# A change to a kernel

A Trainium2 kernel in raw Bass. Each change is traced through the code before it is run; then its result is given, and at the end why.

## The inputs

From the reference program:

~~~python
kernel_name = 'mk_adj_ffn_d1_adj_r2_70d53b'
~~~

The reference program's inputs, by name, type and shape:

~~~text
x: float32 [16, 512, 128]
adj: float32 [16, 512, 512]
L0_gnn_w_se: float32 [3, 128]
L0_gnn_b_se: float32 [3]
L0_gnn_conv1_w: float32 [128, 128, 1]
L0_gnn_bn1_g: float32 [128]
L0_gnn_bn1_b: float32 [128]
L0_gnn_bn1_m: float32 [128]
L0_gnn_bn1_v: float32 [128]
L0_gnn_conv2_w: float32 [128, 128, 17]
L0_gnn_bn2_g: float32 [128]
L0_gnn_bn2_b: float32 [128]
L0_gnn_bn2_m: float32 [128]
L0_gnn_bn2_v: float32 [128]
L0_gnn_w_msg: float32 [128, 128]
L0_gnn_b_msg: float32 [128]
L0_gnn_w_ih: float32 [384, 256]
L0_gnn_b_ih: float32 [384]
L0_gnn_w_hh: float32 [384, 128]
L0_gnn_b_hh: float32 [384]
L0_ffn_gamma: float32 [128]
L0_ffn_beta: float32 [128]
L0_ffn_Wr: float32 [128, 8]
L0_ffn_br: float32 [8]
L0_ffn_W1: float32 [8, 128, 256]
L0_ffn_b1: float32 [8, 256]
L0_ffn_W2: float32 [8, 256, 128]
L0_ffn_b2: float32 [8, 128]
~~~

## The kernel

This version passes the check below. Parts that the changes do not touch are left out, as marked.

~~~python
from contextlib import ExitStack
import numpy as np
import concourse.bass as bass
from concourse import mybir
F32 = mybir.dt.float32
F32R = mybir.dt.float32r
U32 = mybir.dt.uint32
I32 = mybir.dt.int32
ALU = mybir.AluOpType
ACT = mybir.ActivationFunctionType
AX = mybir.AxisListType
P = 128
# ... lines 13 to 16 left out
TAPS = 17
# ... lines 18 to 20 left out
EXPERTS = 8
HALVES = 2
TOP = 2
EPS = 1e-5
TILE = 256
TT = TILE // P
SLOTS = 4
FIRST = 4
RING = 2 * SLOTS
# ... lines 30 to 41 left out
R_W = P
# ... lines 43 to 45 left out
CONV_A = 3
# ... lines 47 to 54 left out
W2 = W1 + 16
BLOCKS = W2 + 16
WCOLS = BLOCKS * P
HALF = NODES // 2
PADDED = NODES + 2 * PAD
(V_G1, V_G2, V_V1, V_V2, V_B1, V_B2, V_M1, V_M2, V_IH, V_HH, V_GAMMA, V_BETA, V_SE, V_EB1, V_BR, V_BM,
 V_WR, V_EB2) = (0, 1, 2, 3, 4, 5, 6, 7, 8, 11, 14, 15, 16, 17, 33, 33 + EXPERTS, 34 + EXPERTS, 34 + 2 * EXPERTS)
VCOLS = V_EB2 + EXPERTS
# ... lines 63 to 72 left out
C_STEP = C_TID + NT
C_TRI8 = C_STEP + LAST
# ... lines 75 to 81 stand in the diff
DENSE_BUFFERS = 3
ROOT_STEPS = 3
# ... lines 84 to 114 left out
def gnn_moe(nc, x, adj_t, weights, vectors, consts, pads, routed, w_all, out):
# ... lines 116 to 118 left out
    with ExitStack() as ctx:
        def sb(name, shape, dt=F32):
            return ctx.enter_context(nc.sbuf_tensor(name, shape, dt))
        def bank(name):
            return ctx.enter_context(nc.psum_tensor(name, [P, 512], F32))
        def sem(name):
            return ctx.enter_context(nc.semaphore(name))
        with ExitStack() as early:
            def once(name, shape, dt=F32):
                return early.enter_context(nc.sbuf_tensor(name, shape, dt))
# ... lines 129 to 134 stand in the diff
        w_t = [sb(f"w_t{i}", [P, XCOLS], F32R) for i in range(RING)]
        yT = [sb(f"yT{i}", [P, TILE]) for i in range(2)]
        y_t = [sb(f"y_t{i}", [P, TT, P]) for i in range(RING)]
# ... lines 138 to 149 stand in the diff
        vec = sb("vec", [P, VCOLS])
        dv = sb("dv", [P, 10])
        cst = sb("cst", [P, CCOLS])
# ... lines 153 to 240 left out
        G0, G1, G2, H0, H1, Y, C2, M = (bank(n) for n in ("G0", "G1", "G2", "H0", "H1", "Y", "C2", "M"))
        DIST = (G2, G1, G0, M)
        LOGITS, RANKS, COUNTS = C2[:, 0:32], C2[:, 32:64], C2[:, 64:64 + EXPERTS]
        XT, HID, YO = (H1, G2), (H0, G0), (Y, G1)
        w_loaded, w_hi_done, w_lo_done = (
            {name: sem(f"{what}_{name}") for name in parts} for what in ("w_loaded", "w_hi", "w_lo"))
        vec_loaded, cst_loaded = sem("vec_loaded"), sem("cst_loaded")
# ... lines 248 to 255 stand in the diff
            sem, ("x_ln_loaded", "x_res_loaded", "adj_loaded", "out_set", "rows_out"))
        pe_xnT, pe_xT, pe_conv1, pe_s, pe_msg, pe_router, pe_dist, pe_rank, pe_conv2, pe_msgT = map(
            sem, ("pe_xnT", "pe_xT", "pe_conv1", "pe_s", "pe_msg", "pe_router", "pe_dist", "pe_rank",
                  "pe_conv2", "pe_msgT"))
        pe_conv_s = sem("pe_conv_s")
        pe_nmp, pe_r, pe_z, pe_hn, pe_n, pe_outT = map(sem, ("pe_nmp", "pe_r", "pe_z", "pe_hn", "pe_n", "pe_outT"))
        xnT_f32, xlT_f32, h1_f32, s_f32, msg_f32, msg_done, gap_tanh, uv_hi, exp_done = map(
            sem, ("xnT_f32", "xlT_f32", "h1_f32", "s_f32", "msg_f32", "msg_done", "gap_tanh", "uv_hi", "exp_done"))
        both_f32, xc_hi, nmp_hi, r_tanh, z_tanh, gh_f32, n_tanh = map(
            sem, ("both_f32", "xc_hi", "nmp_hi", "r_tanh", "z_tanh", "gh_f32", "n_tanh"))
        ln1_step, xl_ready, ln2_step, nb_done, xn_ready, x1_ready, rstd = map(
            sem, ("ln1_step", "xl_ready", "ln2_step", "nb_done", "xn_ready", "x1_ready", "rstd"))
        xlT_hi, xlT_split, odd_hi, odd_split = map(sem, ("xlT_hi", "xlT_split", "odd_hi", "odd_split"))
        rt_step, uv_split, a_prod, xc_pre, xc_split = map(
            sem, ("rt_step", "uv_split", "a_prod", "xc_pre", "xc_split"))
# ... lines 271 to 276 stand in the diff
        w_in = [sem(f"w_in{i}") for i in range(RING)]
        pe_xtT, xT_hi, xT_split, pe_h, gelu_done, pe_y, yT_done, pe_yT, own_step, own_done, y_done, added = map(
            sem, ("pe_xtT", "xT_hi", "xT_split", "pe_h", "gelu_done", "pe_y", "yT_done", "pe_yT", "own_step",
                  "own_done", "y_done", "added"))
# ... lines 281 to 284 left out
        def is_graph(g, n):
            return isinstance(g, int) and g == n
        def flat(tile):
            return tile[:, :, :].rearrange("p t d -> p (t d)")
        def tile_of(g, j):
            n = SLOTS * (g - FIRST) + j
            return n, n % RING, 16 * (n // RING + 1)
# ... lines 292 to 295 left out
        def last_items():
# ... lines 297 to 299 left out
            while n < STREAMED + LAST or k < len(dense):
                if n < STREAMED + LAST:
                    yield m, n, n % RING, 16 * (n // RING + 1)
                    m, n = m + 1, n + 1
                if n > STREAMED + SPACED or n == STREAMED + LAST:
                    for entry in dense[k:k + 1 + n % 2]:
# ... lines 306 to 311 stand in the diff
        def is_tile(item):
            return len(item) == 4
        def last_of_load(k):
            return max(item[0] for item in items if not is_tile(item) and item[4] == k)
# ... lines 316 to 324 left out
        def _(sp):
            def load(name):
                first, blocks, raw = parts[name]
                sp.dma_start(raw, weights[:, first * P:(first + blocks) * P]).then_inc(w_loaded[name], 16)
            sp.dma_start(x_ln[:], x_v[0]).then_inc(x_ln_loaded, 16)
            sp.dma_start(vec[:], vectors).then_inc(vec_loaded, 16)
            sp.dma_start(cst[:], consts).then_inc(cst_loaded, 16)
            for name in ("first", "conv_a", "conv_b"):
                load(name)
            sp.dma_start(adj[:], adj_v[0]).then_inc(adj_loaded, 16)
            load("gates")
# ... lines 336 to 343 stand in the diff
                sp.dma_start(xt[j][:], routed[bass.ds(at, TILE), :].rearrange("(t p) c -> p t c", p=P)).then_inc(
                    xt_in[j], 16)
                sp.dma_start(w_t[j][:].bitcast(F32), w_all[bass.ds(e, 1), :, :].rearrange("e p h -> p (e h)")).then_inc(
# ... lines 347 to 351 left out
            def dense_loads(k):
                if k >= DENSE_BUFFERS:
                    sp.wait_ge(pe_y, last_of_load(k - DENSE_BUFFERS) + 1)
                    sp.wait_ge(yT_done, last_of_load(k - DENSE_BUFFERS) + 1)
                e = DENSE_LOADS[k][0]
                sp.dma_start(wd[k % DENSE_BUFFERS][:].bitcast(F32), w_all[e, :, :]).then_inc(
                    wd_in[k % DENSE_BUFFERS], 16)
            def iteration(g, tail, more, moe):
                d = g - 1
                def next_loads(j):
                    n, slot, loads = tile_of(g + 1, j)
# ... lines 363 to 371 stand in the diff
                        sp.dma_start(out_v[d], x1[:]).then_inc(out_set, 16)
# ... lines 373 to 377 left out
                    sp.dma_start(x_ln[:], x_v[g + 2]).then_inc(x_ln_loaded, 16)
# ... lines 379 to 384 stand in the diff
                if FIRST - 1 <= g < GRAPHS - 1:
# ... lines 386 to 396 left out
            for e in range(EXPERTS):
                at = sp.value_load(t_pad[0:1, e:e + 1], min_val=e * REGION, max_val=e * REGION + TOKENS)
                sp.dma_start(routed[bass.ds(at, TILE), :], pads[0:TILE, :]).then_inc(pads_stored, 16)
# ... lines 400 to 421 left out
        def _(pe):
# ... lines 423 to 427 left out
            def transposes(psum, tile):
                for t in range(NT):
                    last = pe.transpose(psum[:, t * P:(t + 1) * P], tile[:, t * P:(t + 1) * P], ident)
                return last
            def row_transposes(psum, tile, blocks):
                for t in range(blocks):
                    last = pe.transpose(psum[:, t * P:(t + 1) * P], tile[:, t, 0:P], ident)
                return last
            def conv_sum(a, b):
                for i in range(a, b):
                    w = CONV_S + i if i < TAPS_B else CONV_A + i
                    last = product(C2[:, 0:HALF], w, cv_h[:, 2, i:i + HALF], cv_l[:, 2, i:i + HALF],
# ... lines 440 to 442 left out
            def conv_diff(a, b):
                for k in range(a, b):
                    h, i = divmod(k, TAPS_A)
                    last = product(C2[:, h * HALF:(h + 1) * HALF], CONV_A + k, cv_h[:, h, i:i + HALF],
                                   cv_l[:, h, i:i + HALF], start=(i == 0), stop=(k in (TAPS_A - 1, TAPS - 1)))
                if b == TAPS:
                    last.then_inc(pe_conv2, 1)
# ... lines 450 to 456 left out
            def hidden_products(psum, w, x_h, x_l):
                for h in range(HALVES):
# ... lines 459 to 461 left out
                    last = pe.matmul(half, w[:, (2 + h) * P:(3 + h) * P], x_h, start=False, stop=True)
                last.then_inc(pe_h, 1)
            def hidden(n, j, loads, m=None):
                m = n if m is None else m
                pe.wait_ge(xT_split, n + 1)
                pe.wait_ge(w_in[j], loads)
                if m > 0:
                    pe.wait_ge(gelu_done, m if m <= STREAMED else m - 1)
                hidden_products(HID[bank_set(m)], w_t[j], xT_h[n % 2][:], xT_l[n % 2][:])
            def dense_hidden(m, q, e, u, k):
                pe.wait_ge(xd_split, q + 1)
                pe.wait_ge(wd_in[k % DENSE_BUFFERS], 16 * (k // DENSE_BUFFERS + 1))
                pe.wait_ge(gelu_done, m - 1)
# ... lines 475 to 486 stand in the diff
                for t in range(TT):
                    last = pe.transpose(YO[bank_set(m)][:, TILE + t * P:TILE + (t + 1) * P],
                                        yT[m % 2][:, t * P:(t + 1) * P], ident)
                last.then_inc(pe_yT, 1)
            def first(g):
# ... lines 492 to 502 left out
            def iteration(g, tail, more, moe):
# ... lines 504 to 511 left out
                def tile_b(j):
                    if moe:
                        second(tile_of(g, j)[0], w_t[tile_of(g, j)[1]])
                if is_graph(g, 1):
                    pe.wait_ge(w1_loaded, 16)
                    for n in range(16):
# ... lines 518 to 523 stand in the diff
                    pe.wait_ge(w_lo_done["conv_a"], 1)
                pe.wait_ge(odd_split, g + 1)
                if tail:
# ... lines 527 to 536 left out
                if is_graph(g, 0):
                    pe.wait_ge(w_lo_done["conv_b"], 1)
                pe.wait_ge(both_f32, g + 1)
                pe.wait_ge(diff_split, g + 1)
# ... lines 541 to 548 stand in the diff
                if tail:
                    pe.wait_ge(x1_ready, d + 1)
                dist(2)
# ... lines 552 to 560 stand in the diff
                    row_transposes(G0, row, NT).then_inc(pe_xnT, 1)
                if is_graph(g, 0):
# ... lines 563 to 573 left out
                if tail:
                    pe.wait_ge(xnT_f32, d + 1)
                    pe.wait_ge(xc_pre, g + 1)
                    for t in range(NT):
                        last = pe.matmul(LOGITS[:, t * EXPERTS:(t + 1) * EXPERTS], xnT[:, t * P:(t + 1) * P], wr_g[:],
# ... lines 579 to 581 left out
                for j in range(NT):
                    pe.wait_ge(a_prod, NT * g + j + 1)
                    last = pe.matmul(G0[:], msg_t[:, j, :], ex[:, j, :], start=(j == 0), stop=(j == NT - 1))
# ... lines 585 to 616 left out
            pe.wait_ge(w_lo_done["first"], 1)
            first(0)
            head(0)
            run(iteration)
            g = GRAPHS - 1
            back(STREAMED - 1)
# ... lines 623 to 638 stand in the diff
                if 0 <= i - 1:
                    back(items[i - 1][0])
# ... lines 641 to 646 left out
                if i == AT_ROUTE:
                    pe.wait_ge(xnT_f32, g + 1)
                    for t in range(NT):
                        last = pe.matmul(M[:, t * EXPERTS:(t + 1) * EXPERTS], xnT[:, t * P:(t + 1) * P], wr_g[:],
                                         start=True, stop=True)
                    last.then_inc(pe_router, 1)
        @block.scalar
        def _(act):
            def w_hi_part(name):
                first, blocks, raw = parts[name]
# ... lines 657 to 660 left out
                nc.scalar.copy(w_hi[:, first * P:(first + blocks) * P], raw).then_inc(w_hi_done[name], 1)
            def turned(n, s=0, before=None):
                act.wait_ge(pe_xtT, n + 1)
                if n >= 2:
                    act.wait_ge(pe_h, n - 1 if before is None else before + 1)
                nc.scalar.copy(xT_h[n % 2][:], XT[s][:, 0:TILE]).then_inc(xT_hi, 1)
# ... lines 667 to 677 stand in the diff
                    act.wait_ge(pe_yT, m - 1)
                nc.scalar.activation(yT[m % 2][:], YO[bank_set(m)][:, 0:TILE], ACT.Identity,
                                     bias=w[:, X_B2:X_B2 + 1].bitcast(F32)).then_inc(yT_done, 1)
            def normalized_rows(d):
# ... lines 682 to 686 left out
                for t in range(NT):
                    last = nc.scalar.activation(row[:, t, 0:P], x1_of(d)[:, t, :], ACT.Identity, scale=rs[:, t:t + 1],
                                                bias=nb[:, t:t + 1])
                last.then_inc(xn_ready, 1)
# ... lines 691 to 693 left out
            def turned_hi(graph):
                act.wait_ge(pe_xT, graph + 1)
                nc.scalar.copy(xlT_h[:], M[:]).then_inc(xlT_hi, 1)
            def first(g):
# ... lines 698 to 702 left out
            def iteration(g, tail, more, moe):
                d = g - 1
                def tile_turned(j):
                    if (moe and (j < SLOTS or more)) or (g == FIRST - 1 and j == SLOTS):
                        turned(tile_of(g, j)[0])
                def tile_gelu(j):
                    if moe:
# ... lines 710 to 715 stand in the diff
                        results(n, w_t[n % RING])
                act.wait_ge(pe_s, g + 1)
                nc.scalar.activation(s_f[0:64, :], G2[0:64, :], ACT.Identity, bias=vec[0:64, V_SE:V_SE + 1])
                nc.scalar.activation(s_f[64:P, :], G2[64:P, :], ACT.Square,
                                     bias=vec[64:P, V_SE:V_SE + 1]).then_inc(s_f32, 1)
# ... lines 721 to 724 left out
                nc.scalar.copy(v_s[96:P, :], s_f[96:P, :]).then_inc(uv_hi, 1)
# ... lines 726 to 728 left out
                nc.scalar.activation(msg_f, G1[:], ACT.Relu, bias=vec[:, V_BM:V_BM + 1]).then_inc(msg_f32, 1)
# ... lines 730 to 732 left out
                nc.scalar.copy(xlT[:], M[:]).then_inc(xlT_f32, 1)
# ... lines 734 to 742 left out
                nc.scalar.copy(flat(msg_t), M[:]).then_inc(msg_done, 1)
                for j in range(NT):
                    act.wait_ge(pe_dist, NT * g + j + 1)
                    nc.scalar.activation(ex[:, j, :], DIST[j][:], ACT.Exp, scale=2.0).then_inc(exp_done, 1)
                if is_graph(g, 0):
# ... lines 748 to 753 stand in the diff
                    normalized_rows(d)
                tile_results(1)
                if tail:
                    act.wait_ge(pe_xnT, d + 1)
                    nc.scalar.copy(xnT[:], G0[:]).then_inc(xnT_f32, 1)
# ... lines 759 to 783 left out
                nc.scalar.activation(nn[:], tr[:], ACT.Tanh, bias=vec[:, V_IH + 2:V_IH + 3]).then_inc(n_tanh, 1)
# ... lines 785 to 790 left out
            act.wait_ge(dv_step, 6)
            first(0)
# ... lines 793 to 807 stand in the diff
                if i >= 0:
                    item = items[i]
                    results(item[0], w_t[item[2]] if is_tile(item) else wd[item[4] % DENSE_BUFFERS])
                if i == AT_SUM + 2:
                    normalized_rows(d)
                if i == AT_NORM:
                    act.wait_ge(pe_xnT, d + 1)
                    act.wait_ge(xd_split, DENSE - 1)
                    nc.scalar.copy(xnT[:], C2[:]).then_inc(xnT_f32, 1)
# ... lines 817 to 819 left out
        def _(pool):
            def w_lo_part(name):
                first, blocks, raw = parts[name]
# ... lines 823 to 896 left out
        def _(dve):
            def w_lo_part(name):
                first, blocks, raw = parts[name]
# ... lines 900 to 911 left out
            def over(ap, axis, shape):
                return ap.unsqueeze(axis).broadcast_to(shape)
            def carry_wait():
                nc.vector.memset(spare[:], 0.0)
            def statistics(src, which, step, g, scale, bias):
                for t in range(NT):
                    last = nc.vector.bn_stats(st[:, which, t, :], src[:, t, :])
# ... lines 919 to 921 left out
                for t in range(NT):
                    last = nc.vector.bn_aggr(mv[:, which, t, :], st[:, which, t, :])
# ... lines 924 to 927 left out
            def roots(g, a, b):
                first = (2 + 3 * ROOT_STEPS) * g
# ... lines 930 to 957 left out
            def normalize_x(graph):
                if graph == 0:
                    dve.wait_ge(rstd, 1)
                for t in range(NT):
                    last = nc.vector.tensor_scalar(xl[:, t, :], x_ln[:, t, :], mv[:, 1, t, 0:1],
                                                   rs[:, NT + t:NT + t + 1], ALU.subtract, ALU.mult)
                last.then_inc(xl_ready, 1)
            def split_lo(graph):
                dve.wait_ge(xlT_hi, graph + 1)
                nc.vector.tensor_tensor(xlT_l[:], M[:], xlT_h[:].bitcast(F32), ALU.subtract).then_inc(xlT_split, 1)
            def router_steps(d):
# ... lines 969 to 974 left out
                def choose(logits=LOGITS):
                    dve.wait_ge(pe_router, d + 1)
                    step(nc.vector.tensor_tensor(lg[:], logits.rearrange("p (t e) -> p t e", t=NT),
                                                 over(br_b[:], 1, [P, NT, EXPERTS]), ALU.add))
                    carry_wait()
                    for t in range(NT):
                        last = nc.vector.max(top[:, t, :], lg[:, t, :])
# ... lines 982 to 987 stand in the diff
                    step(nc.vector.tensor_copy(pick[:], top_i[:, :, 0:2]))
                    hots = hot[:, :, :, :].rearrange("p t k e -> p (t k) e")
                    picks = pick[:, :, :].rearrange("p t k -> p (t k)")
                    step(nc.vector.tensor_tensor(hots, over(cst[:, C_IOTA:C_IOTA + EXPERTS], 1, [P, NT * 2, EXPERTS]),
                                                 over(picks, 2, [P, NT * 2, EXPERTS]), ALU.is_equal))
# ... lines 993 to 1010 left out
                def place():
# ... lines 1012 to 1025 left out
                    step(nc.vector.tensor_tensor(hot_w[:], hot[:], over(RANKS.rearrange("p (t e) -> p t e", t=NT), 2,
                                                                        [P, NT, 2, EXPERTS]), ALU.mult))
                    step(nc.vector.tensor_reduce(at_f[:].rearrange("p t k -> p (t k)"),
# ... lines 1029 to 1035 stand in the diff
                done = [0]
                every = tiles == LAST
                def step(instruction, wait=True, beside=None):
                    done[0] += 1
                    instruction.then_inc(tab_step, 1)
                    if wait:
                        if beside:
                            next(beside, None)
                        dve.wait_ge(tab_step, first + done[0])
                def count():
                    step(nc.vector.tensor_scalar(t_c[:], COUNTS[0:1, :], float(TILE - 1) if every else 0.0, None,
                                                 ALU.add), wait=False)
                def tables(beside):
                    done[0] = 1
                    dve.wait_ge(tab_step, first + 1)
# ... lines 1051 to 1093 left out
                stack(v_s, s_f, C_DV, 96, P).then_inc(uv_split, 1)
            def tile_lo(n, s=0):
# ... lines 1096 to 1109 stand in the diff
            def weigh(n, m=None):
                m = n if m is None else m
                y = y_t[n % RING][:] if n < STREAMED else y_last[n - STREAMED]
# ... lines 1113 to 1119 stand in the diff
                    dve.wait_ge(rt_step, router_first(ROUTED + q + 1))
                else:
                    dve.wait_ge(y_done, before + 1)
                dve.wait_ge(pe_yT, m + 1)
                for i in range(TT):
                    t = u * TT + i
                    last = nc.vector.scalar_tensor_tensor(
                        out=x1_d[q][:, t, :], in0=YO[bank_set(m)][:, TILE + i * P:TILE + (i + 1) * P],
                        scalar=w_d[q][:, t, e:e + 1], in1=x1_d[q][:, t, :], op0=ALU.mult, op1=ALU.add)
                last.then_inc(y_done, 1)
            def dense_split(q):
# ... lines 1131 to 1133 left out
                nc.vector.tensor_tensor(xd_l[q][:], xnT[:], xd_h[q][:].bitcast(F32), ALU.subtract).then_inc(xd_split, 1)
# ... lines 1135 to 1145 left out
            def shift(d):
                nc.vector.scalar_tensor_tensor(out=nb[:], in0=mv[:, 0, :, 0], scalar=-1.0, in1=rs[:, 0:NT],
                                               op0=ALU.mult, op1=ALU.mult).then_inc(nb_done, 1)
            def first(g):
                dve.wait_ge(h1_f32, g + 1)
                split(h1[:, 1:PADDED:2], cv_h[:, 2, :], cv_l[:, 2, :], odd_hi, odd_split, g)
            def differences(g):
                nc.vector.tensor_tensor(diff[:, 0, :], h1[:, 0:PADDED:2], h1[:, 1:PADDED:2], ALU.subtract)
                nc.vector.tensor_tensor(diff[:, 1, :], h1[:, 2:PADDED + 2:2], h1[:, 1:PADDED:2],
                                    ALU.subtract).then_inc(diff_f32, 1)
                dve.wait_ge(diff_f32, g + 1)
                split(diff[:], cv_h[:, 0:2, :], cv_l[:, 0:2, :], diff_hi, diff_split, g)
# ... lines 1158 to 1185 stand in the diff
                def tile_weigh(j):
# ... lines 1187 to 1192 stand in the diff
                    residual_sum(d, G0)
                tile_own(0)
# ... lines 1195 to 1205 left out
                    normalize_x(g + 1)
                dve.wait_ge(adj_loaded, 16 * g + 16)
# ... lines 1208 to 1213 stand in the diff
                dve.wait_ge(xlT_f32, g + 1)
                if tail:
# ... lines 1216 to 1219 left out
                dve.wait_ge(pe_conv2, g + 1)
                dve.wait_ge(xc_base, g + 1)
# ... lines 1222 to 1227 stand in the diff
                nc.vector.scalar_tensor_tensor(out=xc_l[:], in0=xc[:], scalar=0.0, in1=xc_h[:].bitcast(F32),
# ... lines 1229 to 1234 stand in the diff
                if more and not is_graph(g, GRAPHS - 2):
                    statistics_x(g + 2)
                dve.wait_ge(nmp_hi, g + 1)
                nc.vector.tensor_tensor(nm_l, G0[:], nm_h.bitcast(F32), ALU.subtract).then_inc(nmp_split, 1)
# ... lines 1239 to 1246 left out
                nc.vector.scalar_tensor_tensor(out=tr[:], in0=tr[:], scalar=1.0, in1=gh[:], op0=ALU.add,
                                               op1=ALU.mult).then_inc(gate_step, 1)
# ... lines 1249 to 1251 left out
                nc.vector.scalar_tensor_tensor(out=gr[:], in0=tz[:], scalar=1.0, in1=xlT[:], op0=ALU.add,
                                               op1=ALU.mult).then_inc(gru_step, 1)
                if more:
                    first(g + 1)
# ... lines 1256 to 1261 stand in the diff
                dve.wait_ge(n_tanh, g + 1)
                nc.vector.scalar_tensor_tensor(out=tz[:], in0=tz[:], scalar=-1.0, in1=nn[:], op0=ALU.add,
                                               op1=ALU.mult).then_inc(gru_step, 1)
                dve.wait_ge(gru_step, 3 * g + 2)
                nc.vector.tensor_tensor(gr[:], gr[:], tz[:], ALU.subtract).then_inc(gru_step, 1)
# ... lines 1267 to 1313 left out
            nc.vector.tensor_copy(pre[:, NT, :], cst[:, C_START:C_START + EXPERTS])
            dve.wait_ge(pe_br, 1)
            nc.vector.tensor_tensor(br_b[:], H0[:, 16:16 + EXPERTS], vec[:, V_BR:V_BR + EXPERTS],
                                    ALU.add).then_inc(br_set, 1)
# ... lines 1318 to 1332 stand in the diff
                        weigh(item[1], item[0])
                    else:
                        half = (item[1], item[3])
                        dense_weigh(*item, sums.get(half))
# ... lines 1337 to 1342 left out
                if i == AT_NORM + 1:
# ... lines 1344 to 1349 stand in the diff
    import concourse.bacc as bacc
    from concourse.bass_utils import run_bass_kernel_spmd
    a = {k: np.asarray(v) for k, v in inputs.items()}
    g = {k.removeprefix("L0_gnn_"): v for k, v in a.items()}
# ... lines 1354 to 1402 left out
    w_all = nc.dram_tensor("w_all", (EXPERTS, P, XCOLS), F32, kind="Internal").ap()
# ... lines 1404 to 1407 left out
~~~

## The check

Each version is built for the chip and then run in the instruction-level simulator with its race detector on. The run must end, and the outputs must be finite and agree with the reference within bounds. A version can fail by a data race, a semaphore race, a deadlock, NaN or inf, wrong values, a read of memory that it has not written, or a refusal by the build. The simulator fills memory that was never written with NaN and refuses most reads of bytes that still belong to an earlier tile.

## Change 1, to the kernel above

~~~diff
--- before.py
+++ after.py
@@ -75,7 +75,8 @@
 C_OH = C_TRI8 + EXPERTS * EXPERTS
 CCOLS = C_OH + EXPERTS * EXPERTS
 X_W2 = 4 * P
-X_B1 = X_W2 + 2 * P
+X_W2_LO = X_W2 + 2 * P
+X_B1 = X_W2_LO + 2 * P
 X_B2 = X_B1 + HALVES
 X_OH = X_B2 + 1
 XCOLS = X_B1 + 16
@@ -129,6 +130,7 @@
             w_raw = once("w_raw", [P, (3 + TAPS + TAPS_B) * P])
             gates_raw = once("gates_raw", [P, 9 * P])
             w1_raw = once("w1_raw", [P, 16 * P])
+            w2_raw = once("w2_raw", [P, 16 * P])
             w_s = once("w_s", [P, EXPERTS, XCOLS], F32R)
             beta_b = once("beta_b", [P, P])
         xt = [sb(f"xt{i}", [P, TT, ROW]) for i in range(RING)]
@@ -138,12 +140,13 @@
         xT_h = [sb(f"xT_h{i}", [P, TILE], F32R) for i in range(2)]
         xT_l = [sb(f"xT_l{i}", [P, TILE], F32R) for i in range(2)]
         ge = [sb(f"ge{i}", [P, HALVES, TILE]) for i in range(2)]
-        pick_w = [sb(f"pick_w{i}", [P, TT, EXPERTS]) for i in range(4)]
-        own_w = [sb(f"own_w{i}", [P, TT]) for i in range(4)]
+        ge_h = [sb(f"ge_h{i}", [P, HALVES, TILE], F32R) for i in range(2)]
+        ge_l = [sb(f"ge_l{i}", [P, HALVES, TILE], F32R) for i in range(2)]
+        pick_w = [sb(f"pick_w{i}", [P, TT, EXPERTS]) for i in range(RING)]
+        own_w = [sb(f"own_w{i}", [P, TT]) for i in range(RING)]
         wd = [sb(f"wd{i}", [P, XCOLS], F32R) for i in range(DENSE_BUFFERS)]
         xd_h = [sb(f"xd_h{i}", [P, NODES], F32R) for i in range(DENSE)]
         xd_l = [sb(f"xd_l{i}", [P, NODES], F32R) for i in range(DENSE)]
-        late_end = sb("late_end", [P, 512])
         pool_spare = sb("pool_spare", [P, LAST])
         w_hi = sb("w_hi", [P, SPLIT_BLOCKS * P], F32R)
         w_lo = sb("w_lo", [P, SPLIT_BLOCKS * P], F32R)
@@ -248,8 +251,8 @@
         conv_summed = sem("conv_summed")
         zeroed, rows_set = sem("zeroed"), sem("rows_set")
         dv_step, dv_pow = sem("dv_step"), sem("dv_pow")
-        w1_loaded, w2_loaded, w1_hi, w12_ready, w12_stored = map(
-            sem, ("w1_loaded", "w2_loaded", "w1_hi", "w12_ready", "w12_stored"))
+        w1_loaded, w2_loaded, w1_hi, w2_hi, w12_ready, w12_stored = map(
+            sem, ("w1_loaded", "w2_loaded", "w1_hi", "w2_hi", "w12_ready", "w12_stored"))
         beta_set, pe_br, br_set, pe_b1, b1_set = map(sem, ("beta_set", "pe_br", "br_set", "pe_b1", "b1_set"))
         pads_stored = sem("pads_stored")
         x_ln_loaded, x_res_loaded, adj_loaded, out_set, rows_out = map(
@@ -271,6 +274,7 @@
         diff_f32, diff_hi, diff_split = map(sem, ("diff_f32", "diff_hi", "diff_split"))
         nmp_split, gate_step, gru_step, xc_base = map(sem, ("nmp_split", "gate_step", "gru_step", "xc_base"))
         root_step = sem("root_step")
+        ge_hi, ge_dense_hi, ge_split = map(sem, ("ge_hi", "ge_dense_hi", "ge_split"))
         tab_step, xd_hi, xd_split = map(sem, ("tab_step", "xd_hi", "xd_split"))
         wd_in = [sem(f"wd_in{i}") for i in range(DENSE_BUFFERS)]
         xt_in = [sem(f"xt_in{i}") for i in range(RING)]
@@ -306,6 +310,7 @@
                         yield m, *entry
                         m, k = m + 1, k + 1
         items = list(last_items())
+        dense_number = {item[0]: i for i, item in enumerate(item for item in items if len(item) != 4)}
         number = {item[1]: item[0] for item in items if len(item) == 4}
         def bank_set(m):
             return 0 if m < STREAMED else m % 2
@@ -336,8 +341,7 @@
             sp.wait_ge(xl_ready, 1)
             sp.dma_start(x_ln[:], x_v[1]).then_inc(x_ln_loaded, 16)
             sp.dma_start(w1_raw[:], weights[:, W1 * P:(W1 + 16) * P]).then_inc(w1_loaded, 16)
-            sp.dma_start(w_s[:, :, X_W2:X_W2 + 2 * P].bitcast(F32),
-                         weights[:, W2 * P:(W2 + 16) * P].rearrange("p (e h) -> p e h", e=EXPERTS)).then_inc(w2_loaded, 16)
+            sp.dma_start(w2_raw[:], weights[:, W2 * P:(W2 + 16) * P]).then_inc(w2_loaded, 16)
             sp.dma_start(routed[DUMMY:DUMMY + TAKEN, :], pads[0:TAKEN, :]).then_inc(pads_stored, 16)
             sp.dma_start(out[TOKENS:TOKENS + TAKEN, :], pads[0:TAKEN, 0:P]).then_inc(out_set, 16)
             def tile_loads(j, at, e):
@@ -363,9 +367,6 @@
                     if n >= RING:
                         sp.wait_ge(added, 16 * TT * (n - RING + 1))
                     tile_loads(slot, *chosen[j])
-                if g == 1:
-                    sp.wait_ge(w12_ready, 2)
-                    sp.dma_start(w_all.rearrange("e p h -> p e h"), w_s[:].bitcast(F32)).then_inc(w12_stored, 16)
                 if tail:
                     sp.wait_ge(x1_ready, d + 1)
                     if d < ROUTED:
@@ -379,6 +380,9 @@
                 if FIRST - 1 <= g < GRAPHS - 1:
                     sp.wait_ge(tab_step, TAB_STEPS * (g - 2))
                 sp.dma_start(x_res[:], x_v[g]).then_inc(x_res_loaded, 16)
+                if g == 2:
+                    sp.wait_ge(w12_ready, 3)
+                    sp.dma_start(w_all.rearrange("e p h -> p e h"), w_s[:].bitcast(F32)).then_inc(w12_stored, 16)
                 if g == FIRST - 1:
                     sp.wait_ge(w12_stored, 16)
                     sp.wait_ge(pads_stored, 16)
@@ -475,12 +479,15 @@
                 cols = slice(u * TILE, (u + 1) * TILE)
                 hidden_products(HID[bank_set(m)], wd[k % DENSE_BUFFERS], xd_h[q][:, cols], xd_l[q][:, cols])
             def second(m, w):
-                pe.wait_ge(gelu_done, m + 1)
+                pe.wait_ge(ge_split, m + 1)
                 if m > 0:
                     pe.wait_ge(y_done, m if m <= STREAMED else m - 1)
+                y = YO[bank_set(m)][:, 0:TILE]
                 for h in range(HALVES):
-                    last = pe.matmul(YO[bank_set(m)][:, 0:TILE], w[:, X_W2 + h * P:X_W2 + (h + 1) * P].bitcast(F32),
-                                     ge[m % 2][:, h, :], start=(h == 0), stop=(h == HALVES - 1))
+                    w_hs, w_ls = (w[:, first + h * P:first + (h + 1) * P] for first in (X_W2, X_W2_LO))
+                    pe.matmul(y, w_hs, ge_h[m % 2][:, h, :], start=(h == 0), stop=False)
+                    pe.matmul(y, w_hs, ge_l[m % 2][:, h, :], start=False, stop=False)
+                    last = pe.matmul(y, w_ls, ge_h[m % 2][:, h, :], start=False, stop=(h == HALVES - 1))
                 last.then_inc(pe_y, 1)
             def back(m):
                 pe.wait_ge(yT_done, m + 1)
@@ -518,6 +525,8 @@
                         last = pe.matmul(H0[:, n:n + 1], w1_raw[:, n * P:(n + 1) * P], vec[:, V_BETA:V_BETA + 1],
                                          start=True, stop=True)
                     last.then_inc(pe_b1, 1)
+                if is_graph(g, FIRST):
+                    pe.wait_ge(b1_set, 1)
                 tile_a(0)
                 if is_graph(g, 0):
                     pe.wait_ge(w_lo_done["conv_s"], 1)
@@ -541,8 +550,6 @@
                 conv_diff(0, 4)
                 if is_graph(g, 0):
                     pe.wait_ge(rows_set, 1)
-                if is_graph(g, 1):
-                    pe.wait_ge(b1_set, 1)
                 pe.wait_ge(uv_split, g + 1)
                 dist(0)
                 dist(1)
@@ -552,9 +559,8 @@
                 pe.wait_ge(msg_done, g + 1)
                 dist(3)
                 tile_a(1)
-                conv_diff(4, 14)
+                conv_diff(4, TAPS)
                 tile_b(1)
-                conv_diff(14, TAPS)
                 if tail:
                     pe.wait_ge(xn_ready, d + 1)
                     pe.wait_ge(exp_done, NT * g + 3)
@@ -623,16 +629,16 @@
             pe.wait_ge(nmp_split, GRAPHS)
             pe.wait_ge(r_tanh, GRAPHS)
             pe.wait_ge(z_tanh, GRAPHS)
-            for i in range(-2, len(items) + 1):
-                if i + 2 < len(items) and is_tile(items[i + 2]):
-                    m, n, j, loads = items[i + 2]
+            for i in range(-3, len(items) + 1):
+                if i + 3 < len(items) and is_tile(items[i + 3]):
+                    m, n, j, loads = items[i + 3]
                     turn(n, j, loads, bank_set(m), 1 + (n > STREAMED))
-                if 0 <= i + 1 < len(items):
-                    if is_tile(items[i + 1]):
-                        m, n, j, loads = items[i + 1]
+                if 0 <= i + 2 < len(items):
+                    if is_tile(items[i + 2]):
+                        m, n, j, loads = items[i + 2]
                         hidden(n, j, loads, m)
                     else:
-                        dense_hidden(*items[i + 1])
+                        dense_hidden(*items[i + 2])
                 if 0 <= i < len(items):
                     item = items[i]
                     second(item[0], w_t[item[2]] if is_tile(item) else wd[item[4] % DENSE_BUFFERS])
@@ -667,11 +673,17 @@
             def gelu(m, w):
                 act.wait_ge(pe_h, m + 1)
                 if m >= 2:
-                    act.wait_ge(pe_y, m - 1)
+                    act.wait_ge(ge_split, m - 1)
                 for h in range(HALVES):
                     last = nc.scalar.activation(ge[m % 2][:, h, :], HID[bank_set(m)][:, h * TILE:(h + 1) * TILE], ACT.Gelu,
                                                 bias=w[:, X_B1 + h:X_B1 + h + 1].bitcast(F32))
                 last.then_inc(gelu_done, 1)
+            def hidden_hi(n, m=None):
+                m = n if m is None else m
+                act.wait_ge(gelu_done, m + 1)
+                if m >= 2:
+                    act.wait_ge(pe_y, m - 1)
+                nc.scalar.copy(ge_h[m % 2][:], ge[m % 2][:]).then_inc(ge_hi, 1)
             def results(m, w):
                 act.wait_ge(pe_y, m + 1)
                 if m >= 2:
@@ -710,6 +722,7 @@
                         n, slot, loads = tile_of(g, j)
                         act.wait_ge(w_in[slot], loads)
                         gelu(n, w_t[slot])
+                        hidden_hi(n)
                 def tile_results(j):
                     n = tile_of(g, 0)[0] + j
                     if moe and n >= 0:
@@ -748,6 +761,10 @@
                     act.wait_ge(w1_loaded, 16)
                     nc.scalar.activation(w_s[:, :, 0:2 * P], w1_raw[:].rearrange("p (e h) -> p e h", e=EXPERTS),
                                          ACT.Copy, scale=vec[:, V_GAMMA:V_GAMMA + 1]).then_inc(w1_hi, 1)
+                if is_graph(g, 1):
+                    act.wait_ge(w2_loaded, 16)
+                    nc.scalar.copy(w_s[:, :, X_W2:X_W2 + 2 * P],
+                                   w2_raw[:].rearrange("p (e h) -> p e h", e=EXPERTS)).then_inc(w2_hi, 1)
                 tile_gelu(1)
                 tile_turned(2)
                 if tail:
@@ -793,15 +810,16 @@
             run(iteration)
             d = GRAPHS - 1
             results(STREAMED - 1, w_t[(STREAMED - 1) % RING])
-            for i in range(-2, len(items)):
-                if i + 2 < len(items) and is_tile(items[i + 2]):
-                    m, n, j, loads = items[i + 2]
+            for i in range(-3, len(items)):
+                if i + 3 < len(items) and is_tile(items[i + 3]):
+                    m, n, j, loads = items[i + 3]
                     turned(n, bank_set(m), number[n - 2] if n - 2 in number else n - 2)
-                if i + 1 >= 0 and i + 1 < len(items):
-                    item = items[i + 1]
+                if 0 <= i + 2 < len(items):
+                    item = items[i + 2]
                     if is_tile(item):
                         act.wait_ge(w_in[item[2]], item[3])
                         gelu(item[0], w_t[item[2]])
+                        hidden_hi(item[1], item[0])
                     else:
                         act.wait_ge(wd_in[item[4] % DENSE_BUFFERS], 16 * (item[4] // DENSE_BUFFERS + 1))
                         gelu(item[0], wd[item[4] % DENSE_BUFFERS])
@@ -982,6 +1000,7 @@
                     step(last)
                     step(nc.vector.tensor_tensor(gap[:], top[:, :, 0], top[:, :, 1], ALU.subtract), wait=False)
                     assert done[0] == ROUTER_GAP
+                def take_two():
                     for t in range(NT):
                         last = nc.vector.max_index(top_i[:, t, :], top[:, t, :], lg[:, t, :])
                     step(last)
@@ -1029,7 +1048,7 @@
                                                  hot_w[:, :, :, :].rearrange("p t k e -> p (t k) e"), AX.X, ALU.add))
                     step(nc.vector.tensor_copy(at_u[:], at_f[:].rearrange("p t k -> p (t k)")), wait=False)
                     assert done[0] == ROUTER_STEPS
-                return choose, place
+                return choose, take_two, place
             def table_steps(d, tiles, table):
                 start, expert = t_start[table], t_expert[table]
                 first = TAB_STEPS * (d - 1)
@@ -1096,14 +1115,23 @@
                 dve.wait_ge(xT_hi, n + 1)
                 nc.vector.tensor_tensor(xT_l[n % 2][:], XT[s][:, 0:TILE], xT_h[n % 2][:].bitcast(F32),
                                         ALU.subtract).then_inc(xT_split, 1)
+            def hidden_lo(m, hi_done, count):
+                dve.wait_ge(hi_done, count)
+                nc.vector.tensor_tensor(ge_l[m % 2][:], ge[m % 2][:], ge_h[m % 2][:].bitcast(F32),
+                                        ALU.subtract).then_inc(ge_split, 1)
+            def dense_hidden_split(m):
+                dve.wait_ge(gelu_done, m + 1)
+                dve.wait_ge(pe_y, m - 1)
+                nc.vector.tensor_copy(ge_h[m % 2][:], ge[m % 2][:]).then_inc(ge_dense_hi, 1)
+                hidden_lo(m, ge_dense_hi, dense_number[m] + 1)
             def own_weight(n, j, loads):
                 dve.wait_ge(w_in[j], loads)
                 dve.wait_ge(xt_in[j], loads)
-                nc.vector.tensor_tensor(pick_w[n % 4][:], xt[j][:, :, R_W:R_W + EXPERTS],
+                nc.vector.tensor_tensor(pick_w[n % RING][:], xt[j][:, :, R_W:R_W + EXPERTS],
                                         over(w_t[j][:, X_OH:X_OH + EXPERTS].bitcast(F32), 1, [P, TT, EXPERTS]),
                                         ALU.mult).then_inc(own_step, 1)
                 dve.wait_ge(own_step, n + 1)
-                nc.vector.tensor_reduce(own_w[n % 4][:], pick_w[n % 4][:], AX.X, ALU.add).then_inc(own_done, 1)
+                nc.vector.tensor_reduce(own_w[n % RING][:], pick_w[n % RING][:], AX.X, ALU.add).then_inc(own_done, 1)
             def take_places(n, j, loads):
                 dve.wait_ge(xt_in[j], loads)
                 nc.vector.tensor_copy(ids[:, n - STREAMED, :], xt[j][:, :, R_ID].bitcast(U32))
@@ -1113,7 +1141,7 @@
                 dve.wait_ge(pe_yT, m + 1)
                 dve.wait_ge(own_done, n + 1)
                 nc.vector.tensor_tensor(y, YO[bank_set(m)][:, TILE:2 * TILE].rearrange("p (t d) -> p t d", t=TT),
-                                        over(own_w[n % 4][:], 2, [P, TT, P]), ALU.mult).then_inc(y_done, 1)
+                                        over(own_w[n % RING][:], 2, [P, TT, P]), ALU.mult).then_inc(y_done, 1)
             def dense_weigh(m, q, e, u, k, before):
                 if before is None:
                     dve.wait_ge(xn_ready, ROUTED + q + 1)
@@ -1158,28 +1186,37 @@
             def iteration(g, tail, more, moe):
                 d = g - 1
                 if tail:
-                    choose, place = router_steps(d)
+                    choose, take_two, place = router_steps(d)
                     if 0 < d < ROUTED:
                         count = table_of(d)[0]
-                if is_graph(g, 1):
-                    dve.wait_ge(w1_hi, 1)
-                    nc.vector.scalar_tensor_tensor(
-                        out=w_s[:, :, 2 * P:4 * P], in0=w1_raw[:].rearrange("p (e h) -> p e h", e=EXPERTS),
-                        scalar=vec[:, V_GAMMA:V_GAMMA + 1], in1=w_s[:, :, 0:2 * P].bitcast(F32), op0=ALU.mult,
-                        op1=ALU.subtract).then_inc(w12_ready, 1)
-                    dve.wait_ge(w2_loaded, 16)
-                    dve.wait_ge(pe_b1, 1)
-                    nc.vector.tensor_tensor(w_s[:, :, X_B1:X_B1 + HALVES].bitcast(F32),
-                                            H0[:, 0:16].rearrange("p (e h) -> p e h", h=HALVES),
-                                            vec[:, V_EB1:V_EB1 + 16].rearrange("p (e h) -> p e h", h=HALVES),
-                                            ALU.add).then_inc(b1_set, 1)
-                    nc.vector.tensor_copy(w_s[:, :, X_B2].bitcast(F32), vec[:, V_EB2:V_EB2 + EXPERTS])
-                    nc.vector.tensor_copy(w_s[:, :, X_OH:X_OH + EXPERTS].bitcast(F32),
-                                          cst[:, C_OH:C_OH + 64].rearrange("p (e f) -> p e f", f=EXPERTS))
-                    nc.vector.memset(w_s[:, :, X_OH + EXPERTS:].bitcast(F32), 0.0).then_inc(w12_ready, 1)
+                def expert_weights():
+                    if is_graph(g, 1):
+                        dve.wait_ge(w1_hi, 1)
+                        nc.vector.scalar_tensor_tensor(
+                            out=w_s[:, :, 2 * P:4 * P], in0=w1_raw[:].rearrange("p (e h) -> p e h", e=EXPERTS),
+                            scalar=vec[:, V_GAMMA:V_GAMMA + 1], in1=w_s[:, :, 0:2 * P].bitcast(F32), op0=ALU.mult,
+                            op1=ALU.subtract).then_inc(w12_ready, 1)
+                        dve.wait_ge(pe_b1, 1)
+                        nc.vector.tensor_tensor(w_s[:, :, X_B1:X_B1 + HALVES].bitcast(F32),
+                                                H0[:, 0:16].rearrange("p (e h) -> p e h", h=HALVES),
+                                                vec[:, V_EB1:V_EB1 + 16].rearrange("p (e h) -> p e h", h=HALVES),
+                                                ALU.add).then_inc(b1_set, 1)
+                        nc.vector.tensor_copy(w_s[:, :, X_B2].bitcast(F32), vec[:, V_EB2:V_EB2 + EXPERTS])
+                        nc.vector.tensor_copy(w_s[:, :, X_OH:X_OH + EXPERTS].bitcast(F32),
+                                              cst[:, C_OH:C_OH + 64].rearrange("p (e f) -> p e f", f=EXPERTS))
+                        nc.vector.memset(w_s[:, :, X_OH + EXPERTS:].bitcast(F32), 0.0).then_inc(w12_ready, 1)
+                    if is_graph(g, 2):
+                        dve.wait_ge(w2_hi, 1)
+                        nc.vector.tensor_tensor(
+                            w_s[:, :, X_W2_LO:X_W2_LO + 2 * P], w2_raw[:].rearrange("p (e h) -> p e h", e=EXPERTS),
+                            w_s[:, :, X_W2:X_W2 + 2 * P].bitcast(F32), ALU.subtract).then_inc(w12_ready, 1)
                 def tile_split(j):
                     if (moe and (j < SLOTS or more)) or (g == FIRST - 1 and j == SLOTS):
                         tile_lo(tile_of(g, j)[0])
+                def tile_hidden(j):
+                    if moe:
+                        n = tile_of(g, j)[0]
+                        hidden_lo(n, ge_hi, n + 1)
                 def tile_own(j):
                     if moe:
                         own_weight(*tile_of(g, j))
@@ -1187,6 +1224,7 @@
                     n = tile_of(g, 0)[0] + j
                     if moe and n >= 0:
                         weigh(n)
+                tile_hidden(0)
                 tile_split(1)
                 operands_lo(g)
                 if tail:
@@ -1208,6 +1246,8 @@
                 for j in range(NT):
                     dve.wait_ge(exp_done, NT * g + j + 1)
                     nc.vector.tensor_tensor(ex[:, j, :], ex[:, j, :], adj[:, j, :], ALU.mult).then_inc(a_prod, 1)
+                    if j == 0:
+                        tile_hidden(1)
                 tile_split(2)
                 tile_own(1)
                 dve.wait_ge(both_f32, g + 1)
@@ -1222,6 +1262,7 @@
                 nc.vector.scalar_tensor_tensor(out=pairs, in0=C2[:].rearrange("p (h m) -> p m h", h=2),
                                                scalar=dv[:, D_SC2:D_SC2 + 1], in1=pairs, op0=ALU.mult,
                                                op1=ALU.add).then_inc(xc_pre, 1)
+                expert_weights()
                 if more:
                     split_lo(g + 1)
                 dve.wait_ge(xc_hi, g + 1)
@@ -1229,6 +1270,9 @@
                                                op0=ALU.max, op1=ALU.subtract).then_inc(xc_split, 1)
                 if tail:
                     choose()
+                tile_hidden(2)
+                if tail:
+                    take_two()
                     if d >= ROUTED:
                         dense_split(d - ROUTED)
                 tile_weigh(1)
@@ -1256,6 +1300,7 @@
                 dve.wait_ge(pe_n, g + 1)
                 dve.wait_ge(gate_step, 2 * g + 1)
                 nc.vector.tensor_tensor(tr[:], tr[:], C2[:], ALU.add).then_inc(gate_step, 1)
+                tile_hidden(3)
                 tile_split(4)
                 tile_weigh(2)
                 tile_own(3)
@@ -1318,15 +1363,21 @@
             dve.wait_ge(br_set, 1)
             run(iteration)
             d = GRAPHS - 1
-            choose, place = router_steps(d)
+            choose, take_two, place = router_steps(d)
             sums = {}
             dve.wait_ge(pe_nmp, GRAPHS)
-            for i in range(-2, len(items) + 1):
-                if i + 2 < len(items) and is_tile(items[i + 2]):
-                    m, n, j, loads = items[i + 2]
+            for i in range(-3, len(items) + 1):
+                if i + 3 < len(items) and is_tile(items[i + 3]):
+                    m, n, j, loads = items[i + 3]
                     tile_lo(n, bank_set(m))
                     take_places(n, j, loads)
                     own_weight(n, j, loads)
+                if 0 <= i + 1 < len(items):
+                    item = items[i + 1]
+                    if is_tile(item):
+                        hidden_lo(item[0], ge_hi, item[1] + 1)
+                    else:
+                        dense_hidden_split(item[0])
                 if i >= 1:
                     item = items[i - 1]
                     if is_tile(item):
@@ -1344,6 +1395,7 @@
                     dense_split(DENSE - 1)
                 if i == AT_ROUTE + 1:
                     choose(M[:, 0:NT * EXPERTS])
+                    take_two()
                 if i == AT_ROUTE + 2:
                     place()
 def kernel(**inputs):
~~~

### Trace

1. Hunks in order.
- Constants: X_W2 = 512, X_W2_LO = 768, X_B1 = 1024, X_B2 = 1026, X_OH = 1027, XCOLS = 1040 (was 784). This widens w_s, w_t, wd and w_all.
- New `w2_raw` [P, 2048] in the `early` scope.
- New ge_h, ge_l (two each); pick_w and own_w go from 4 to RING = 8; `late_end` is removed.
- New semaphores w2_hi, ge_hi, ge_dense_hi, ge_split; new `dense_number`.
- SP: W2 loads into w2_raw; the w_all store moves from g == 1 (w12_ready 2) to g == 2 (w12_ready 3).
- PE: `second` waits on ge_split and issues six F32R matmuls; the b1_set wait moves from g == 1 to g == 4; conv_diff is merged; the last loop runs turn at i+3 and hidden at i+2.
- ACT: gelu waits on ge_split; new hidden_hi; W2 hi copy at g == 1; the last loop is shifted likewise.
- DVE: choose is split; new hidden_lo and dense_hidden_split; the expert weight block moves later, after xc_pre; tile_hidden(0..3) is added; the last loop is shifted.

2. Space, per partition. Persistent growth: w_t 8 x 1024, wd 3 x 1024, ge_h and ge_l 4 x 2048, pick_w and own_w about 288, less late_end 2048. The net is about 17.3 KiB. The early scope grows by 8192 (w2_raw) plus 8 x 1024 (w_s) = 16 KiB. The other buffers are left out, so no total can be formed.

3. Aliasing of `early` with later buffers. The `with ExitStack() as early` block closes before xt, so xt, w_t, yT, y_t, xT, ge and the rest reuse its bytes. Early sizes:
- w_raw is (20 + TAPS_B) x 512; `conv_diff` uses divmod(k, TAPS_A) over 17 taps in two halves, so TAPS_A = 9 and TAPS_B is probably 8, giving 14336.
- gates_raw 4608, w1_raw 8192, w2_raw 8192, w_s 33280, beta_b 512. The sum is about 69120.

The overlay: xt is 8 x 2 x ROW x 4 with ROW at least 137 (R_W + EXPERTS + an id), so at least 8768. w_t is 33280, yT 2048, y_t 8192, xT_h and xT_l 4096, ge 4096, ge_h and ge_l 8192, pick_w and own_w 576, wd 12480. That reaches about 81700 by the end of wd, which exceeds 69120. So the early bytes end inside wd even without `late_end`, and pool_spare and w_hi lie beyond them. The overlay buffers are first written at g >= FIRST - 1 = 3, behind `sp.wait_ge(w12_stored, 16)`. That store follows w12_ready 3, which follows the last read of w2_raw.

4. w_s columns and w12_ready. Writers are 0:256 (ACT, w1_hi), 256:512 (DVE, count 1), 512:768 (ACT, w2_hi), 768:1024 (DVE at g == 2, count 3), and 1024:1040 (add, two copies, memset, count 2). All 1040 columns are written. The three increments come from one FIFO queue. The third waits on w2_hi, and w2_hi waits on w2_loaded. The store at g == 2 sits after the x_res load, and DVE reaches expert_weights(2) without any later SP DMA among those printed.

5. The H0 bank at g == 1. PE writes `H0[:, n:n + 1]` at the start of iteration 1. DVE now reads `H0[:, 0:16]` only after `xc_pre`, which follows `pe_conv2`. The removed `pe.wait_ge(b1_set, 1)` stood after conv_diff(0, 4) and before dist(0). The question is whether PE writes H0 between those points and g == 4.
- DIST is (G2, G1, G0, M), and conv uses C2. The printed H0 writers are the b1 matmuls, HID[0] (moe only, g >= 4, now behind b1_set), and the pe_br result read before the loop.
- The gate matmuls in 585 to 616 are left out. They come after `pe.wait_ge(xc_pre, g + 1)` and need the xc split.
- `xc_split` is incremented after expert_weights() on DVE's queue, so any product of xc_l is behind the H0 read.
- Lines 527 to 536 are also left out; they precede the old wait and so could not have used H0 in the passing order.

The removed wait opens no printed overlap.

6. Streamed tile chain. For tile n the order is pe_h n+1, gelu, hidden_hi (waits `gelu_done` n+1, and `pe_y` n-1 for the last reader of ge_h[n % 2]), hidden_lo (waits `ge_hi` n+1), then second (waits `ge_split` n+1).
- ge_l[n % 2] is rewritten behind ge_hi n+1, which is behind pe_y n-1.
- gelu(n) rewrites ge[n % 2] behind ge_split n-1, which covers both readers of n-2.
- For n = 0, 1 the slots are fresh. For n = 5 the waits are ge_split 4, pe_y 4, ge_hi 6.

7. Deadlock inside an iteration.
- tile_hidden(0) is DVE's first act. It needs xT_split n+1, which tile_split(4) of the previous iteration gave (g == 3 with j == SLOTS for n = 0).
- tile_hidden(1) comes after a_prod j = 0. ACT's tile_gelu(1) follows the four exps and needs hidden(1), which PE issues at tile_a(1) after dist(3), behind tile_split(1). PE's a_prod waits come after tile_b(1), and tile_hidden(1) needs none of them.
- tile_hidden(2) follows choose, which needs pe_router, issued before the a_prod matmuls. It precedes tile_weigh(1), while second(2) needs y_done from weigh(1); hidden(2) needs only gelu_done.
- tile_hidden(3) follows the pe_n wait. A cycle needs tile_b(3) before pe_n; that placement is left out.

8. Last loop, with m = S + index and S = STREAMED.
- PE step i runs turn(i+3), hidden(i+2), second(i), back(i-1).
- ACT step i runs turned(i+3), gelu(i+2), results(i).
- DVE step i runs tile_lo(i+3), split(i+1), weigh(i-1).

gelu(i+2) needs ge_split of item i, given at DVE step i-1. hidden_hi(i+2) needs pe_y of item i. second(i) needs that same split and y_done of i-2, also from DVE step i-1. DVE step i-1 needs turned(i+2) and ge_hi of item i, both from earlier ACT steps, and back(i-2) from PE step i-1. No cycle forms.

On the first trips, item 0 waits for ge_split S-1 and pe_y S-1, and item 1 for S; the main loop supplies these.

ge_hi counts only tiles, in order of n, so `item[1] + 1` is exact. ge_dense_hi counts by `dense_number`. ge_split is incremented once per m, in order, from DVE alone.

9. Deeper lookahead.
- own_w: own_weight at i+3 and weigh at i-1 leave up to five live entries, and RING = 8 holds them.
- xT slots: turned(n) waits for pe_h of tile n-2, which covers xT_h and, through xT_hi, xT_l.
- XT bank: turn gets bank_set(m) and `1 + (n > STREAMED)`; its body is left out. G2 and H1 have no other printed user here.
- HID reuse is closed by `gelu_done` m-1, for the first item by m.
- wd ring: dense_hidden(i+2) needs load k, which waits for pe_y and yT_done of last_of_load(k-3). With at least one item per load, that item is i-1 or earlier. Its second ran at PE step i-1, and its results at ACT step i-1 needs only back(i-3).
- xd_split for the last dense graph is now needed one step earlier. The AT_ constants are left out; the earlier need matters only if that graph's items sit near AT_NORM + 1.

10. Operands and values. ge_h and ge_l are F32R outputs of ScalarE and VectorE, not of a DMA. The hi part is read back through `.bitcast(F32)`. The six matmuls form one group with start on the first, N = 256. The sum is hi·hi + hi·lo + lo·hi, and only lo·lo is dropped. take_two keeps the step count and follows choose; the inserted hidden_lo touches neither top nor lg.

11. Weighing. No fault is certain from the printed lines. The possible ones, in order, are SBUF space at build (17 KiB more), a cycle around tile_hidden(3) or xd_split in the last loop, and a bank overlap on H0. The riskiest new access is DVE's late read of `H0[:, 0:16]`, closed by `pe.wait_ge(b1_set, 1)` at g == FIRST and by xc_split following it. A pass is expected.

Verdict before the run: it passes the check (chance of passing: 62 in 100).

### Result

The version passed the check.

## Why change 1 passed

A near version failed with a data race:

~~~text
RaceCondition: Single-core race (core 0)
READ(own_w0) without proper synchronization with prior op WRITE(own_w0) which is DVE instruction #1861, but this READ is only synchronized with DVE instructions through #1860.
Prior Instruction I-13832 : DVE TensorReduce wait:S[own_step]>=53 out=[dt.float32@own_w0_set:[[2, 128], [1, 2]]] in=[dt.float32@pick_w0_set:[[16, 128], [8, 2], [1, 8]]] op=AluOpType.add axis=AxisListType.X  update:S[own_done]++1
[cut]
~~~

From that version to this one:

~~~diff
--- before.py
+++ after.py
@@ -143,6 +143,6 @@
         ge_h = [sb(f"ge_h{i}", [P, HALVES, TILE], F32R) for i in range(2)]
         ge_l = [sb(f"ge_l{i}", [P, HALVES, TILE], F32R) for i in range(2)]
-        pick_w = [sb(f"pick_w{i}", [P, TT, EXPERTS]) for i in range(4)]
-        own_w = [sb(f"own_w{i}", [P, TT]) for i in range(4)]
+        pick_w = [sb(f"pick_w{i}", [P, TT, EXPERTS]) for i in range(RING)]
+        own_w = [sb(f"own_w{i}", [P, TT]) for i in range(RING)]
         wd = [sb(f"wd{i}", [P, XCOLS], F32R) for i in range(DENSE_BUFFERS)]
         xd_h = [sb(f"xd_h{i}", [P, NODES], F32R) for i in range(DENSE)]
@@ -1128,9 +1128,9 @@
                 dve.wait_ge(w_in[j], loads)
                 dve.wait_ge(xt_in[j], loads)
-                nc.vector.tensor_tensor(pick_w[n % 4][:], xt[j][:, :, R_W:R_W + EXPERTS],
+                nc.vector.tensor_tensor(pick_w[n % RING][:], xt[j][:, :, R_W:R_W + EXPERTS],
                                         over(w_t[j][:, X_OH:X_OH + EXPERTS].bitcast(F32), 1, [P, TT, EXPERTS]),
                                         ALU.mult).then_inc(own_step, 1)
                 dve.wait_ge(own_step, n + 1)
-                nc.vector.tensor_reduce(own_w[n % 4][:], pick_w[n % 4][:], AX.X, ALU.add).then_inc(own_done, 1)
+                nc.vector.tensor_reduce(own_w[n % RING][:], pick_w[n % RING][:], AX.X, ALU.add).then_inc(own_done, 1)
             def take_places(n, j, loads):
                 dve.wait_ge(xt_in[j], loads)
@@ -1142,5 +1142,5 @@
                 dve.wait_ge(own_done, n + 1)
                 nc.vector.tensor_tensor(y, YO[bank_set(m)][:, TILE:2 * TILE].rearrange("p (t d) -> p t d", t=TT),
-                                        over(own_w[n % 4][:], 2, [P, TT, P]), ALU.mult).then_inc(y_done, 1)
+                                        over(own_w[n % RING][:], 2, [P, TT, P]), ALU.mult).then_inc(y_done, 1)
             def dense_weigh(m, q, e, u, k, before):
                 if before is None:
~~~

The weak place is the own_w ring in VectorE's last loop. Step i now runs `own_weight` for `items[i + 3]` before `weigh` for `items[i - 1]`. With consecutive tiles, five weights are live, and writer and reader lie four tiles apart. Before change 1 the lookahead was `items[i + 2]`, three apart, which kept `own_w[n % 4]` safe. `range(RING)` and `n % RING`, with RING = 8, keep it right.

The near version kept 4 slots. Its message names a TensorReduce waiting `own_step>=53`, so n = 52 and slot 52 % 4 = 0, own_w0. The read is cut from the message; it is likely `weigh` of tile 48, also slot 0. That read's wait on `own_done` is `dve.wait_ge(own_done, n + 1)`, 49, while the write of tile 52 is increment 53. With RING the slots are 4 and 0.

The rule comes from the code: a slot must not be rewritten before its reader runs. The message shows that VectorE's queue order did not synchronize this read with that write, and the Trainium skill, "VectorE: DVE Perf Modes", states that a same-engine read-after-write can be stale. On a chip tile 48 would likely be scaled by tile 52's weights (not run).

The trace in hindsight. Step 9 decided it: five live own_w entries, eight slots. Step 11 ranked the H0 read riskiest, while the near version broke on own_w.

Step 3, "end inside wd": its own sizes reach 69248 before wd, above 69120, so the early bytes end before wd. Step 7, "hidden(2) needs only gelu_done": `hidden` also waits on xT_split and w_in.

Step 3 guessed TAPS_B and ROW. Steps 5, 7 and 9 rested on left-out lines.

The pass settles SBUF space at build. In the simulator it also settles the cycles around tile_hidden(3) and xd_split and the H0 overlap: this version shows none of them.

To carry over. When a software pipeline's lookahead grows, recount for every `n % k` ring the distance between the writer's index and the last reader's index within one step. Where the writer runs before the reader in the step, as `own_weight` does before `weigh`, the ring needs more slots than that distance, even when writer and reader share an engine.
